# A change to a kernel

A Trainium2 kernel in raw Bass. Each change is traced through the code before it is run; then its result is given, and at the end why.

## The inputs

The reference program's inputs, by name, type and shape:

~~~text
x: float32 [8, 256, 256]
ctx_1024: float32 [8, 77, 256]
L0_attn_Wq: float32 [256, 16, 64]
L0_attn_Wkv_down: float32 [256, 64]
L0_attn_Wk_up: float32 [64, 16, 64]
L0_attn_Wv_up: float32 [64, 16, 64]
L0_attn_Wout: float32 [16, 64, 256]
L0_xattn_q_w: float32 [256, 256]
L0_xattn_q_b: float32 [256]
L0_xattn_kv_w: float32 [512, 256]
L0_xattn_kv_b: float32 [512]
L0_xattn_qn_w: float32 [16]
L0_xattn_qn_b: float32 [16]
L0_xattn_kn_w: float32 [16]
L0_xattn_kn_b: float32 [16]
L0_xattn_out_w: float32 [256, 256]
L0_xattn_out_b: float32 [256]
L0_ffn_gate_w: float32 [8, 256]
L0_ffn_w_gate: float32 [8, 1024, 256]
L0_ffn_w_up: float32 [8, 1024, 256]
L0_ffn_w_down: float32 [8, 256, 1024]
L1_attn_wq: float32 [256, 1024]
L1_attn_wk: float32 [256, 1024]
L1_attn_wv: float32 [256, 1024]
L1_attn_wo: float32 [1024, 256]
L1_attn_rel_emb: float32 [32, 16]
L1_xattn_Wq: float32 [256, 256]
L1_xattn_Wkv: float32 [512, 256]
L1_xattn_Wout: float32 [256, 256]
L1_xattn_bout: float32 [256]
L1_ffn_norm1_w: float32 [256]
L1_ffn_norm2_w: float32 [256]
L1_ffn_wq: float32 [256, 256]
L1_ffn_wk: float32 [256, 256]
L1_ffn_wv: float32 [256, 256]
L1_ffn_wo: float32 [256, 256]
L1_ffn_router_w: float32 [256, 8]
L1_ffn_sh_gate: float32 [256, 512]
L1_ffn_sh_up: float32 [256, 512]
L1_ffn_sh_down: float32 [512, 256]
L1_ffn_e_gate: float32 [8, 256, 512]
L1_ffn_e_up: float32 [8, 256, 512]
L1_ffn_e_down: float32 [8, 512, 256]
~~~

## The kernel

This version passes the check below. Parts that the changes do not touch are left out, as marked.

~~~python
from contextlib import ExitStack
import concourse.bass as bass
from concourse import mybir
F32 = mybir.dt.float32
F32R = mybir.dt.float32r
BF16 = mybir.dt.bfloat16
I32 = mybir.dt.int32
U32 = mybir.dt.uint32
ALU = mybir.AluOpType
ACT = mybir.ActivationFunctionType
AX_X = mybir.AxisListType.X
P = 128
# ... lines 13 to 17 left out
KD = D // P
# ... lines 19 to 41 left out
class Chain:
    def __init__(self, eng, sem, before):
        self.eng, self.sem, self.before, self.n = eng, sem, before, 0
# ... lines 45 to 47 left out
    def wait(self):
        self.eng.wait_ge(self.sem, self.before + self.n)
    def __call__(self, ins):
        self.done(ins)
        self.wait()
# ... lines 53 to 79 left out
def context_stage(nc, name, kind, consts, x_in, x_out, w, gate_w=None, aff=None):
# ... lines 81 to 93 left out
    with ExitStack() as ctx:
        def sb(n, shape, dt=F32):
            return ctx.enter_context(nc.sbuf_tensor(f"{name}_{n}", shape, dt))
        sem = Semaphores(nc, name)
# ... lines 98 to 732 left out
        def _(dve):
# ... lines 734 to 760 left out
            def set_tables():
# ... lines 762 to 773 left out
                wstep.wait()
# ... lines 775 to 845 left out
            def spread(b):
# ... lines 847 to 850 left out
                step.wait()
                for t in range(TT):
                    step.done(dve.bn_aggr(mv[:, t, :], stats[:, t, :]))
                step.wait()
# ... lines 855 to 970 left out
def narrow_stage(nc, name, kind, consts, x_in, x_out, w, extra_out=None):
# ... lines 972 to 985 left out
    with ExitStack() as ctx:
        def sb(n, shape, dt=F32):
            return ctx.enter_context(nc.sbuf_tensor(f"{name}_{n}", shape, dt))
        sem = Semaphores(nc, name)
# ... lines 990 to 1539 left out
        def _(dve):
# ... lines 1541 to 1545 left out
            def front_stats(b):
# ... lines 1547 to 1549 left out
                fstep.wait()
                for t in range(TT):
                    fstep.done(dve.bn_aggr(fmv[:, t, :], fstats[:, t, :]))
                fstep.wait()
# ... lines 1554 to 1577 left out
            if rope:
# ... lines 1579 to 1607 left out
                wstep.wait()
# ... lines 1609 to 1650 left out
            def spread(b):
# ... lines 1652 to 1656 left out
                step.wait()
                for t in range(TT):
                    step.done(dve.bn_aggr(mv[:, t, :], stats[:, t, :]))
                step.wait()
# ... lines 1661 to 1748 left out
def wide_stage(nc, name, kind, consts, x_in, x_out, w):
# ... lines 1750 to 1760 left out
    with ExitStack() as ctx:
# ... lines 1762 to 1766 left out
        sem = Semaphores(nc, name)
# ... lines 1768 to 2202 left out
        def _(dve):
# ... lines 2204 to 2245 left out
            def spread(b):
# ... lines 2247 to 2249 left out
                step.wait()
                for t in range(TT):
                    step.done(dve.bn_aggr(mv[:, t, :], stats[:, t, :]))
                step.wait()
# ... lines 2254 to 2293 left out
            else:
                dve.wait_ge(halves, 3)
                row_max(0)
                row_max(1)
            inverse(0)
            for g in range(G):
                b, p = divmod(g, NP)
                if g + 2 < G:
                    row_max(g + 2)
                if g + 1 < G:
                    inverse(g + 1)
                if g >= 2:
                    out_low(g - 2)
                if (b, p, 0) in SLOTS:
                    take(*ORDER[SLOTS[b, p, 0]])
                copy_turned(g)
                if (b, p, 1) in SLOTS:
                    take(*ORDER[SLOTS[b, p, 1]])
                if b and p == 3:
                    spread(b - 1)
                if b and p == 5:
                    finish(b - 1)
            out_low(G - 2)
            out_low(G - 1)
            take(("out",), B - 1)
            spread(B - 1)
            finish(B - 1)
def expert_choice_stage(nc, consts, x_in, x_out, a):
    ident = consts[0]
    E, I = 8, 1024
    K = S // E * 2
    SL = B * K
    ST = SL // P
    IC = I // P
    BE = B * E
    GR = NT // ST
    sums = nc.dram_tensor("ec_sums", [B * S, D], F32).ap()
    x_rows = x_in.rearrange("b p t d -> b t p d").rearrange("b t p d -> (b t p) d")
    shelf_life = ExitStack()
    shelf = shelf_life.enter_context(nc.sbuf_tensor("shelf", [P, 2 * 2 * KD * I], F32))
    with ExitStack() as ctx:
        def sb(n, shape, dt=F32):
            return ctx.enter_context(nc.sbuf_tensor(f"ec_{n}", shape, dt))
        aff = sb("aff", [P, TT, B, E])
        name, kind, held_in, held_out, held_w = consts[6].pop()
        context_stage(nc, name, kind, consts, held_in, held_out, held_w, a["L0_ffn_gate_w"], aff)
        sem = Semaphores(nc, "ec")
        ctx.callback(sem.close)
        xt = sb("x", [P, NT, D])
        acc = xt
        rowx = sb("rowx", [P, NT])
        work = sb("work", [BE, 2, S])
        top = sb("top", [BE, K])
        top_at = sb("top_at", [BE, K], U32)
        twice = sb("twice", [BE, 2, 2, K])
        batch_at = sb("batch_at", [P, BE])
        token = sb("token", [P, BE])
        token_at = sb("token_at", [P, ST, E], U32)
        share = sb("share", [P, ST, E])
        halves = sb("halves", [P, NT])
        xr = sb("xr", [P, 2, ST, D])
        wg, wu = (shelf[:, n * 2 * KD * I:(n + 1) * 2 * KD * I].rearrange("p (r c i) -> p r c i", r=2, c=KD) for n in range(2))
        wd = sb("wd", [P, 2, IC, D])
        wt = sb("wt", [P, 2, 2, KD, I], F32R)
        xs = sb("xs", [P, 2, KD, SL], F32R)
        sg = sb("sg", [P, 2, SL])
        hidden = sb("h", [P, 3, SL])
        hT = sb("hT", [P, 2, IC, SL], F32R)
        wdt = sb("wdt", [P, 2, IC, D], F32R)
        yk = sb("yk", [P, 2, ST, D])
        stats = sb("stats", [P, NT, 6])
        mv = sb("mv", [P, NT, 2])
        rstd = sb("rstd", [P, NT])
        shift = sb("shift", [P, NT])
        psG = ctx.enter_context(nc.psum_tensor("ec_psG", [P, 2, 512], F32))
        psU = ctx.enter_context(nc.psum_tensor("ec_psU", [P, 2, 512], F32))
        psX = ctx.enter_context(nc.psum_tensor("ec_psX", [P, 2, 512], F32))
        psA = ctx.enter_context(nc.psum_tensor("ec_psA", [P, 2, 512], F32))
        up_loaded, down_loaded = [sem("up_loaded0"), sem("up_loaded1")], [sem("down_loaded0"), sem("down_loaded1")]
        sums_set = sem("sums_set")
        aff_ready, affT_ready, made = sem("aff_ready"), sem("affT_ready"), sem("made")
        route, twice_ready, twice_turned, tokens_ready, shares_ready = (
            sem("route"), sem("twice_ready"), sem("twice_turned"), sem("tokens_ready"), sem("shares_ready"))
        rows_loaded = [sem("rows_loaded0"), sem("rows_loaded1")]
        x_turned, x_high, x_rest = sem("x_turned"), sem("x_high"), sem("x_rest")
        w_high, w_rest = sem("w_high"), sem("w_rest")
        d_high, d_rest = sem("d_high"), sem("d_rest")
        up_ready, silu_ready, h_ready = sem("up_ready"), sem("silu_ready"), sem("h_ready")
        h_high, h_rest = sem("h_high"), sem("h_rest")
        y_ready, y_taken, y_added = sem("y_ready"), sem("y_taken"), sem("y_added")
        last_added = [sem(f"last_added{s}") for s in range(ST)]
        sums_loaded = [sem(f"sums_loaded{s}") for s in range(ST)]
        ln_step, var_ready, rstd_ready, shift_ready = sem("ln_step"), sem("var_ready"), sem("rstd_ready"), sem("shift_ready")
        next_in = sem("next_in")
        out_ready, stored = sem("out_ready"), sem("stored")
        wg_d = a["L0_ffn_w_gate"].rearrange("e (c p) i -> e p c i", p=P)
        wu_d = a["L0_ffn_w_up"].rearrange("e (c p) i -> e p c i", p=P)
        wd_d = a["L0_ffn_w_down"].rearrange("e (c p) d -> e p c d", p=P)
        with nc.Block() as block:
            @block.sync
            def _(sp):
                def load_up(e):
                    sp.dma_start(wg[:, e % 2, :, :], wg_d[e, :, :, :]).then_inc(up_loaded[e % 2], 16)
                    sp.dma_start(wu[:, e % 2, :, :], wu_d[e, :, :, :]).then_inc(up_loaded[e % 2], 16)
                def load_down(e):
                    sp.dma_start(wd[:, e % 2, :, :], wd_d[e, :, :, :]).then_inc(down_loaded[e % 2], 16)
                load_up(0)
                sp.dma_start(sums.rearrange("(p r) d -> p (r d)", p=P), x_rows.rearrange("(p r) d -> p (r d)", p=P))\
                    .then_inc(sums_set, 16)
                load_down(0)
                sp.wait_ge(rows_loaded[0], 16 * ST)
                load_up(1)
                load_down(1)
                for e in range(2, E):
                    sp.wait_ge(w_rest, 2 * (e - 1))
                    load_up(e)
                    sp.wait_ge(y_ready, 2 * (e - 1))
                    load_down(e)
                sp.wait_ge(w_rest, 2 * E)
                for n, k in enumerate("qkvo"):
                    src = a["L1_attn_w" + k].rearrange("(c p) k -> p c k", p=P)
                    sp.dma_start(shelf[:, n * KD * I:(n + 1) * KD * I].rearrange("p (c k) -> p c k", c=src.shape[1]), src)\
                        .then_inc(next_in, 16)
                for s in range(ST):
                    sp.wait_ge(last_added[s], 16)
                    sp.dma_start(acc[:, GR * s:GR * (s + 1), :],
                                 sums[GR * s * P:GR * (s + 1) * P, :].rearrange("(t p) d -> p t d", p=P))\
                        .then_inc(sums_loaded[s], 16)
                for s in range(ST):
                    sp.wait_ge(out_ready, GR * (s + 1))
                    b = GR * s // TT
                    sp.dma_start(x_out[b:b + GR // TT, :, :, :].rearrange("b p t d -> p b t d"),
                                 acc[:, GR * s:GR * (s + 1), :].rearrange("p (b t) d -> p b t d", t=TT)).then_inc(stored, 16)
                sp.wait_ge(stored, 16 * ST)
                sp.wait_ge(next_in, 16 * 4)
            @block.gpsimd
            def _(pool):
                pool.iota(batch_at[:], pattern=[[S, B], [0, E]], base=0, channel_multiplier=0,
                          allow_small_or_imprecise_dtypes=True).then_inc(made, 1)
                pool.memset(halves[:], -0.5).then_inc(made, 1)
                pool.wait_ge(made, 2)
                def gather(e):
                    if e >= 2:
                        pool.wait_ge(x_turned, e - 1)
                    for s in range(ST):
                        pool.indirect_dma_start(xr[:, e % 2, s, :], None, x_rows,
                                                bass.IndirectOffsetOnAxis(ap=token_at[:, s, e:e + 1], axis=0))\
                            .then_inc(rows_loaded[e % 2], 16)
                def add(e):
                    if e:
                        pool.wait_ge(y_added, 16 * ST * e)
                    else:
                        pool.wait_ge(sums_set, 16)
                    for s in range(ST):
                        pool.wait_ge(y_taken, e * ST + s + 1)
                        pool.indirect_dma_start(sums, bass.IndirectOffsetOnAxis(ap=token_at[:, s, e:e + 1], axis=0),
                                                yk[:, e % 2, s, :], None, compute_op=ALU.add)\
                            .then_inc(y_added if e < E - 1 else last_added[s], 16)
                pool.wait_ge(tokens_ready, 2)
                gather(0)
                gather(1)
                for e in range(E):
                    add(e)
                    if e + 2 < E:
                        gather(e + 2)
                for s in range(ST):
                    pool.wait_ge(var_ready, s + 1)
                    at = slice(GR * s, GR * (s + 1))
                    pool.tensor_tensor(rstd[:, at], rstd[:, at], halves[:, at], ALU.pow).then_inc(rstd_ready, 1)
            @block.tensor
            def _(pe):
                def turn_rows(e):
                    pe.wait_ge(rows_loaded[e % 2], 16 * ST * (e // 2 + 1))
                    if e:
                        pe.wait_ge(x_rest, KD * e)
                    for c in range(KD):
                        for s in range(ST):
                            last = pe.transpose(psX[:, c, s * P:(s + 1) * P], xr[:, e % 2, s, c * P:(c + 1) * P], ident[:])
                    last.then_inc(x_turned, 1)
                def up(e, i):
                    if e or i >= 2:
                        pe.wait_ge(h_ready, e * IC + (i - 1))
                    for j, ps in enumerate((psG, psU)):
                        products = [(c, a, b) for c in range(KD) for a, b in ((0, 0), (0, 1), (1, 0))]
                        for n, (c, a, b) in enumerate(products):
                            last = pe.matmul(ps[:, i % 2, :], wt[:, a, j, c, i * P:(i + 1) * P], xs[:, b, c, :],
                                             start=(n == 0), stop=(n == len(products) - 1))
                    last.then_inc(up_ready, 1)
                def down(e):
                    pe.wait_ge(d_rest, e + 1)
                    for half in range(2):
                        if e:
                            pe.wait_ge(y_taken, (e - 1) * ST + 2 * half + 2)
                        for s in (2 * half, 2 * half + 1):
                            for i in range(IC):
                                if s == 0:
                                    pe.wait_ge(h_rest, e * IC + i + 1)
                                for n, (a, b) in enumerate(((0, 0), (0, 1), (1, 0))):
                                    last = pe.matmul(psA[:, half, s % 2 * D:(s % 2 + 1) * D], hT[:, a, i, s * P:(s + 1) * P],
                                                     wdt[:, b, i, :], start=(i + n == 0), stop=(i == IC - 1 and n == 2))
                        last.then_inc(y_ready, 1)
                pe.wait_ge(aff_ready, 1)
                for t in range(TT):
                    last = pe.transpose(psU[0:BE, 0, t * P:(t + 1) * P],
                                        aff[:, t, :, :].rearrange("p b e -> p (b e)"), ident[:])
                last.then_inc(affT_ready, 1)
                for j in range(2):
                    pe.wait_ge(twice_ready, j + 1)
                    pe.transpose(psU[:, 1 - j, 0:BE], twice[:, j, :, :].rearrange("p d k -> p (d k)"),
                                 ident[:BE, :BE]).then_inc(twice_turned, 1)
                turn_rows(0)
                for e in range(E):
                    pe.wait_ge(w_rest, 2 * e + 2)
                    pe.wait_ge(x_rest, KD * (e + 1))
                    if e == 0:
                        pe.wait_ge(shares_ready, 2)
                    for i in range(IC):
                        up(e, i)
                    if e + 1 < E:
                        turn_rows(e + 1)
                    down(e)
            @block.scalar
            def _(act):
                def weight_high(e):
                    act.wait_ge(up_loaded[e % 2], 32 * (e // 2 + 1))
                    for j, raw in enumerate((wg, wu)):
                        act.activation(wt[:, 0, j, :, :], raw[:, e % 2, :, :], ACT.Copy).then_inc(w_high, 1)
                def row_high(e):
                    act.wait_ge(x_turned, e + 1)
                    for c in range(KD):
                        act.activation(xs[:, 0, c, :], psX[:, c, :], ACT.Copy).then_inc(x_high, 1)
                def down_high(e):
                    act.wait_ge(down_loaded[e % 2], 16 * (e // 2 + 1))
                    if e:
                        act.wait_ge(y_ready, 2 * e)
                    act.activation(wdt[:, 0, :, :], wd[:, e % 2, :, :], ACT.Copy).then_inc(d_high, 1)
                def hidden_high(e, i):
                    act.wait_ge(h_ready, e * IC + i + 1)
                    if e:
                        act.wait_ge(y_ready, 2 * e)
                    act.activation(hT[:, 0, i, :], hidden[:, (e * IC + i) % 3, :], ACT.Copy).then_inc(h_high, 1)
                weight_high(0)
                row_high(0)
                for e in range(E):
                    for i in range(IC):
                        act.wait_ge(up_ready, e * IC + i + 1)
                        if e or i >= 2:
                            act.wait_ge(h_ready, e * IC + i - 1)
                        act.activation(sg[:, i % 2, :], psG[:, i % 2, :], ACT.Silu).then_inc(silu_ready, 1)
                        if i:
                            hidden_high(e, i - 1)
                        if i == 3:
                            down_high(e)
                    hidden_high(e, IC - 1)
                    if e + 1 < E:
                        row_high(e + 1)
                        weight_high(e + 1)
                    if e >= 2:
                        act.wait_ge(y_added, 16 * ST * (e - 1))
                    for s in range(ST):
                        act.wait_ge(y_ready, 2 * e + s // 2 + 1)
                        act.activation(yk[:, e % 2, s, :], psA[:, s // 2, s % 2 * D:(s % 2 + 1) * D], ACT.Copy,
                                       scale=share[:, s, e:e + 1]).then_inc(y_taken, 1)
                for s in range(ST):
                    act.wait_ge(shift_ready, s + 1)
                    for t in range(GR * s, GR * (s + 1)):
                        act.activation(acc[:, t, :], acc[:, t, :], ACT.Identity, bias=shift[:, t:t + 1],
                                       scale=rstd[:, t:t + 1]).then_inc(out_ready, 1)
            @block.vector
            def _(dve):
                ch = Chain(dve, route, 0)
                def weight_rest(e):
                    for j, raw in enumerate((wg, wu)):
                        dve.wait_ge(w_high, 2 * e + j + 1)
                        dve.tensor_tensor(wt[:, 1, j, :, :], raw[:, e % 2, :, :], wt[:, 0, j, :, :], ALU.subtract)\
                            .then_inc(w_rest, 1)
                def down_rest(e):
                    dve.wait_ge(d_high, e + 1)
                    dve.tensor_tensor(wdt[:, 1, :, :], wd[:, e % 2, :, :], wdt[:, 0, :, :], ALU.subtract).then_inc(d_rest, 1)
                def hidden_rest(e, i):
                    dve.wait_ge(h_high, e * IC + i + 1)
                    dve.tensor_tensor(hT[:, 1, i, :], hidden[:, (e * IC + i) % 3, :], hT[:, 0, i, :], ALU.subtract).then_inc(h_rest, 1)
                def row_rest(e):
                    for c in range(KD):
                        dve.wait_ge(x_high, KD * e + c + 1)
                        dve.tensor_tensor(xs[:, 1, c, :], psX[:, c, :], xs[:, 0, c, :], ALU.subtract).then_inc(x_rest, 1)
                dve.wait_ge(made, 2)
                flat = aff[:].rearrange("p t b e -> p (t b) e")
                ch(dve.tensor_reduce(rowx[:], flat, AX_X, ALU.add))
                ch(dve.reciprocal(rowx[:], rowx[:]))
                dve.tensor_tensor(flat, flat, bcast(rowx[:], 2, E), ALU.mult).then_inc(aff_ready, 1)
                dve.wait_ge(affT_ready, 1)
                ch(dve.tensor_copy(work[:, 0, :], psU[0:BE, 0, 0:S]))
                for r in range(K // 8):
# ... lines 2588 to 2594 stand in the diff
                ch(dve.tensor_tensor(token[:], psU[:, 1, 0:BE], batch_at[:], ALU.add))
                for h in range(2):
                    at = slice(h * K, (h + 1) * K)
                    dve.tensor_copy(token_at[at, :, :], token[at, :].rearrange("p (s h e) -> p s h e", h=2, e=E)[:, :, h, :])\
                        .then_inc(tokens_ready, 1)
                dve.wait_ge(twice_turned, 2)
                for h in range(2):
                    at = slice(h * K, (h + 1) * K)
# ... lines 2603 to 2608 stand in the diff
                    for i in range(IC):
                        dve.wait_ge(silu_ready, e * IC + i + 1)
                        if e or i >= 3:
                            dve.wait_ge(h_rest, e * IC + i - 2)
                        dve.tensor_tensor(hidden[:, (e * IC + i) % 3, :], sg[:, i % 2, :], psU[:, i % 2, :], ALU.mult).then_inc(h_ready, 1)
                        if i:
                            hidden_rest(e, i - 1)
                        if i == 4:
                            down_rest(e)
                    hidden_rest(e, IC - 1)
                    if e + 1 < E:
                        row_rest(e + 1)
                        weight_rest(e + 1)
                def center(s):
                    at = slice(GR * s, GR * (s + 1))
                    dve.wait_ge(rstd_ready, s + 1)
                    dve.scalar_tensor_tensor(out=shift[:, at], in0=mv[:, at, 0], scalar=-1.0, in1=rstd[:, at],
                                             op0=ALU.mult, op1=ALU.mult).then_inc(shift_ready, 1)
                step = Chain(dve, ln_step, 0)
                for s in range(ST):
                    at = slice(GR * s, GR * (s + 1))
                    dve.wait_ge(sums_loaded[s], 16)
                    for t in range(GR * s, GR * (s + 1)):
                        step.done(dve.bn_stats(stats[:, t, :], acc[:, t, :]))
                    step.wait()
                    for t in range(GR * s, GR * (s + 1)):
                        step.done(dve.bn_aggr(mv[:, t, :], stats[:, t, :]))
                    step.wait()
                    dve.tensor_scalar(rstd[:, at], mv[:, at, 1], LN_EPS, None, ALU.add).then_inc(var_ready, 1)
                    if s:
                        center(s - 1)
                center(ST - 1)
    consts[6].append((shelf_life, shelf))
def moe_stage(nc, consts, x_in, base_in, x_out, a):
    ident, blank, rows, sums = consts[0], consts[3], consts[4], consts[5]
    E, F, K = 8, 512, 2
    FC = F // P
    KT = K * NT
    NR = rows.shape[0] // P
    NG = NT + NR
    RX, RY = 6, 3
    GR = 4
    with ExitStack() as ctx:
        def sb(n, shape, dt=F32):
            return ctx.enter_context(nc.sbuf_tensor(f"moe_{n}", shape, dt))
        sem = Semaphores(nc, "moe")
        ctx.callback(sem.close)
        wts = sb("wts", [P, E + 1, 3, KD * F])
        router = sb("router", [P, KD, E])
        hx = sb("hx", [P, NT, ROW])
        with nc.sbuf_tensor("moe_xT", [P, NT, KD, P], F32) as xT:
            pass
        wt_in_xT = sb("wt_in_xT", [P, 2, 2, KD * F], F32R)
        wt = [sb("wt", [P, 2, 2, KD * F], F32R), wt_in_xT]
        acc = sb("acc", [P, NT, D])
        xg = sb("xg", [P, RX, ROW])
        xs = sb("xs", [P, 2, 2, KD * P], F32R)
        h = sb("h", [P, F])
        hT = sb("hT", [P, 2, FC, P])
        y = sb("y", [P, RY, D])
        below = sb("below", [P, P])
        every = sb("every", [P, P])
        iota = sb("iota", [P, E])
        fill = sb("fill", [P, 16])
        nth = sb("nth", [1, NR])
        keep = sb("keep", [P, E, KT])
        euler = sb("euler", [P, NT])
        halves = sb("halves", [P, NT])
        pr = sb("pr", [P, NT, E])
        rest = sb("rest", [P, NT, E])
        cand = sb("cand", [P, NT, E])
        hot = sb("hot", [P, K, NT, E])
        r1 = sb("r1", [P, NT])
        top = sb("top", [P, K, NT])
        first = sb("first", [P, NT])
        weight = sb("weight", [P, K, NT])
        total = sb("total", [P, E, KT])
        upto = sb("upto", [P, E, KT])
        over = sb("over", [P, E, 16])
        tiles = sb("tiles", [P, E])
# ... lines 2689 to 2727 left out
        with nc.Block() as block:
            @block.sync
            def _(sp):
# ... lines 2731 to 2758 left out
                for k in range(K):
# ... lines 2760 to 2778 left out
            def _(pool):
# ... lines 2780 to 2802 left out
                for k in range(K):
# ... lines 2804 to 2993 left out
            def _(dve):
                ch = Chain(dve, route, 0)
                lg = psR[:, 0:NT * E].rearrange("p (t e) -> p t e", e=E)
                def probabilities():
# ... lines 2998 to 3000 left out
                    ch(dve.tensor_reduce(r1[:], lg, AX_X, ALU.max, negate=True))
                    dve.tensor_tensor(pr[:], lg, bcast(r1[:], 2, E), ALU.add).then_inc(shifted, 1)
                    dve.wait_ge(exps, 1)
                    ch(dve.tensor_reduce(r1[:], pr[:], AX_X, ALU.add))
                    ch(dve.reciprocal(r1[:], r1[:]))
                    ch(dve.tensor_tensor(pr[:], pr[:], bcast(r1[:], 2, E), ALU.mult))
                def choose(k, src):
                    ch(dve.tensor_reduce(top[:, k, :], src[:], AX_X, ALU.max))
                    ch(dve.tensor_tensor(cand[:], src[:], bcast(top[:, k, :], 2, E), ALU.is_lt))
                    ch(dve.scalar_tensor_tensor(out=cand[:], in0=cand[:], scalar=64.0, in1=bcast(iota[:], 1, NT),
                                                op0=ALU.mult, op1=ALU.add))
                    ch(dve.tensor_reduce(first[:], cand[:], AX_X, ALU.min))
# ... lines 3013 to 3015 left out
                    else:
                        ch(last)
                        ch(dve.scalar_tensor_tensor(out=rest[:], in0=hot[:, 0, :, :], scalar=-2.0, in1=pr[:],
# ... lines 3019 to 3021 left out
                def combine():
                    dve.wait_ge(gap_exp, 1)
                    ch(dve.tensor_scalar(r1[:], weight[:, 1, :], 1.0, None, ALU.add))
                    ch(dve.reciprocal(weight[:, 0, :], r1[:]))
                    dve.tensor_tensor(weight[:, 1, :], weight[:, 1, :], weight[:, 0, :], ALU.mult).then_inc(weights_ready, 1)
                def counts():
                    dve.wait_ge(ranks_ready, 1)
                    ch(dve.tensor_copy(total[:], psR[:, KT * E:2 * KT * E].rearrange("p (n e) -> p e n", e=E)))
                    ch(dve.tensor_tensor_scan(upto[:].rearrange("p e n -> p (e n)"), keep[:].rearrange("p e n -> p (e n)"),
                                              total[:].rearrange("p e n -> p (e n)"), 0.0, ALU.mult, ALU.add))
                    ch(dve.tensor_tensor(over[:], bcast(upto[:, :, KT - 1], 2, 16), bcast(fill[:], 1, E), ALU.is_gt))
                    ch(dve.tensor_reduce(tiles[:], over[:], AX_X, ALU.add))
                    ch(dve.tensor_tensor_scan(tiles_upto[:], every[:, 0:E], tiles[:], 0.0, ALU.mult, ALU.add))
                    ch(dve.tensor_tensor(begin[:], tiles_upto[:], tiles[:], ALU.subtract))
                def places():
                    ch(dve.tensor_tensor(upto[:], upto[:], total[:], ALU.subtract))
                    ch(dve.tensor_scalar(begin[:], begin[:], float(P), None, ALU.mult))
                    ch(dve.tensor_tensor(upto[:], upto[:], bcast(begin[:], 2, KT), ALU.add))
                    ch(dve.tensor_tensor(place[:], psR[:, 0:KT * E].rearrange("p (n e) -> p n e", e=E),
                                         upto[:].rearrange("p e n -> p n e"), ALU.add))
                    ch(dve.tensor_tensor(place[:], place[:], hot[:].rearrange("p k t e -> p (k t) e"), ALU.mult))
                    ch(dve.tensor_reduce(place_sum[:], place[:], AX_X, ALU.add))
                    dve.tensor_copy(place_at[:], place_sum[:]).then_inc(place_ready, 1)
                def owners():
                    ch(dve.tensor_tensor(passed[:], bcast(tiles_upto[0:1, :], 1, NR), bcast(nth[:], 2, E), ALU.is_le))
                    ch(dve.tensor_reduce(owner[:], passed[:], AX_X, ALU.add))
                    ch(dve.tensor_scalar(owner[:], owner[:], float(E - 1), None, ALU.min))
# ... lines 3049 to 3125 left out
                for n in range(NT // GR):
# ... lines 3127 to 3130 left out
                    step.wait()
                    for t in range(GR * n, GR * (n + 1)):
                        step.done(dve.bn_aggr(mv[:, t, :], stats[:, t, :]))
                    step.wait()
# ... lines 3135 to 3214 left out
~~~

## The check

Each version is built for the chip and then run in the instruction-level simulator with its race detector on. The run must end, and the outputs must be finite and agree with the reference within bounds. A version can fail by a data race, a semaphore race, a deadlock, NaN or inf, wrong values, a read of memory that it has not written, or a refusal by the build. The simulator fills memory that was never written with NaN and refuses most reads of bytes that still belong to an earlier tile.

## Change 1, to the kernel above

~~~diff
--- before.py
+++ after.py
@@ -2588,7 +2588,9 @@
                     best = top[:, 8 * r:8 * (r + 1)]
                     ch(dve.max(best, work[:, r % 2, :]))
                     ch.done(dve.max_index(top_at[:, 8 * r:8 * (r + 1)], best, work[:, r % 2, :]))
-                    ch(dve.match_replace(work[:, 1 - r % 2, :], best, work[:, r % 2, :], -1.0))
+                    if r < K // 8 - 1:
+                        ch(dve.match_replace(work[:, 1 - r % 2, :], best, work[:, r % 2, :], -1.0))
+                ch.wait()
                 dve.tensor_copy(twice[:, 0, :, :], bcast(top_at[:], 1, 2)).then_inc(twice_ready, 1)
                 dve.tensor_copy(twice[:, 1, :, :], bcast(top[:], 1, 2)).then_inc(twice_ready, 1)
                 dve.wait_ge(twice_turned, 1)
@@ -2603,6 +2605,7 @@
                     dve.tensor_copy(share[at, :, :],
                                     psU[at, 0, 0:BE].rearrange("p (s h e) -> p s h e", h=2, e=E)[:, :, h, :])\
                         .then_inc(shares_ready, 1)
+                dve.wait_ge(rows_loaded[0], 16)
                 weight_rest(0)
                 row_rest(0)
                 for e in range(E):
~~~

### Trace

1. The diff, in order.
 - Hunk 1a: `dve.match_replace(work[:, 1 - r % 2, :], ...)` now runs only for `r < K // 8 - 1`. It touches `work`, `best`, and the chain `ch` on semaphore `route`.
 - Hunk 1b: a `ch.wait()` after the round loop, before the two copies into `twice`.
 - Hunk 2: `dve.wait_ge(rows_loaded[0], 16)` on the vector queue before `weight_rest(0)`. It touches semaphore `rows_loaded[0]` only.

2. Sizes first. `twice[:, j, :, :]` gives 2*K columns that transpose onto psU's 128 partitions and is sliced by `slice(h * K, (h + 1) * K)`, which fits K = 64. With `K = S // E * 2` and E = 8, S = 256. `xs[:, 1, c, :]` is SL wide against 512 columns of `psX[:, c, :]`, so SL = 512, B = 8, ST = SL // P = 4. Rounds: K // 8 = 8, r = 0..7.

3. Hunk 1a, rounds by hand.
 - r = 0: max and max_index read `work[:, 0]`, match_replace writes `work[:, 1]`.
 - r = 3: reads half 1, writes half 0.
 - r = 6: reads half 0, writes half 1.
 - r = 7: max and max_index read half 1, and the replace that would write half 0 is skipped.
 Does anything read half 0 after r = 7? The lines that follow read `top_at`, `top`, `psU`, `batch_at`, `token` and others; none names `work`. The skipped result was dead, so values are unchanged.

4. Hunk 1b. In the old loop the wait inside `ch(match_replace)` also covered the max_index that had only `ch.done`. For r = 7 that wait is gone. Can `dve.tensor_copy(twice[:, 0, :, :], bcast(top_at[:], 1, 2))` then read the last eight columns of `top_at` stale? The Trainium skill's VectorE page says that the drain does not make a same-engine read-after-write safe, so a wait is needed. `ch.wait()` is `wait_ge(self.sem, self.before + self.n)`, and the count includes everything passed to `done` (its body is left out, but `__call__` uses it the same way). The wait therefore includes the r = 7 max_index. `top` was already waited for by `ch(dve.max(...))`. Covered.

5. Does the shorter chain upset another waiter on `route`? In this stage's printed blocks only `Chain(dve, route, 0)` uses it, and the next `ch(...)` for `token` counts from the reduced n. Increments and expected values move together.

6. Hunk 2: who raises `rows_loaded[0]`? `gather(e)` with e even: `for s in range(ST)` issues four indirect DMAs, each `.then_inc(rows_loaded[e % 2], 16)`. gather(0) brings it from 0 to 64; gather(2) takes it to 128, and so on. Nothing waits between the four issues.

7. Can the new wait hang? gather(0) needs `tokens_ready` at 2, which the vector queue raises before this line. The four loads need nothing from the vector engine afterwards, so the value reaches 64 and the wait ends.

8. Can gather(2) add to the count while the wait is open? On the pool it follows `add(0)`, which needs `y_taken` 1, hence `y_ready`, hence `down(0)` with `d_rest` at 1, from `down_rest(0)` after the new wait. That increment is ordered later.

9. What does a value of 16 mean among gather(0)'s four loads? The DMA page of the Trainium skill says that a transfer's 16 increments come from separate SDMA engines finishing independently, and that two in-flight DMAs sharing one semaphore can meet an intermediate threshold with mixed increments. So 16 may be load s = 0 complete, or several +1s from loads 0, 1, 2 and 3 together. Different increments can meet this wait.

10. Do the other waits on it have that trait? `sp.wait_ge(rows_loaded[0], 16 * ST)` waits for 64, and `pe.wait_ge(rows_loaded[e % 2], 16 * ST * (e // 2 + 1))` waits for 64, 128 and so on: full totals, needing every issued increment. Where a single DMA's finish matters, the code has one semaphore each, as `last_added[s]` and `sums_loaded[s]`. The new threshold is the one partial total.

11. Does the ambiguity corrupt data? `weight_rest` reads `wg`, `wu` and `wt`, gated by `w_high`; `row_rest` reads `psX` and `xs`, gated by `x_high`. Neither touches `xr`. So there is no data race and no wrong value; the fault is in the semaphore itself.

12. Weighing: hunk 1 is sound, its riskiest read being `top_at`, closed by `ch.wait()`. Hunk 2 places a wait for 16 on a semaphore that four unordered DMAs raise to 64, on every schedule. The forecast is that the race detector reports a semaphore race at that wait. The remaining doubt is whether the detector treats the pool's DMAs as ordered.

Verdict before the run: it fails with a semaphore race (chance of passing: 13 in 100).

### Result

The version failed with a semaphore race.

~~~text
SemaphoreRace: DVE (I-11084) waits for semaphore $115 ec_rows_loaded0 >= 16, which can be met by Pool (I-8453) (incremented it to 16) and also by Pool (I-8462) (incremented it to 64): on hardware the wait may pass after either.
~~~

## Trying a fix

Step 9 found it: the DVE wait for `ec_rows_loaded0 >= 16` sits among the four increments of `gather(0)`, which end at 64, so the Pool DMA that ends at 16 and the one that ends at 64 can each meet it. The wait has to ask for the full total, `16 * ST`, as the sync queue does.

~~~diff
--- before.py
+++ after.py
@@ -2606,5 +2606,5 @@
                                     psU[at, 0, 0:BE].rearrange("p (s h e) -> p s h e", h=2, e=E)[:, :, h, :])\
                         .then_inc(shares_ready, 1)
-                dve.wait_ge(rows_loaded[0], 16)
+                dve.wait_ge(rows_loaded[0], 16 * ST)
                 weight_rest(0)
                 row_rest(0)
~~~

At 64 every increment of `gather(0)` is needed, so no subset can meet the wait. The next increments, from `gather(2)`, follow `add(0)`, which needs `y_taken` and so `down_rest(0)`, ordered after this wait. The wait ends, because `gather(0)` needs only `tokens_ready`, raised earlier on the vector queue. The remaining risk is a fault in the first hunk that the message hid; its `ch.wait()` appears to cover the last `max_index`. Chance of passing: 93 in 100.

The patched version passed the check.

The run confirms that a wait for `16 * ST` raises no race in the simulator; the patched version was not run on a chip. The patch cures the fault. It orders `weight_rest(0)` after all four loads of `gather(0)`. The forecast's "needs only `tokens_ready`" is false: `pool.wait_ge(made, 2)` stands before `gather(0)` too, met by the pool's own `iota` and `memset`. No run tested hunk 1 alone, but the patched version contains it and passed.

## Why change 1 failed

The deciding rule is in the Trainium skill's DMA page: the engines finish independently, and increments of in-flight DMAs that share a semaphore can fill a threshold before a given DMA has landed. Before the change, the tensor queue's wait for the full total already protected `row_rest`, which comes behind `x_turned`; `weight_rest` uses nothing of the gathered rows.

On a chip the wait could pass early, but the code after it does no damage: `weight_rest` and `row_rest` do not read `xr`, and are gated by `w_high` and `x_high`, the latter behind `x_turned` and the full total of 64. Only the checker objects; a chip run is not run.

The trace in hindsight. The forecast before the run of change 1 was right. Steps 9 and 10 decided it, and both hold. Steps 4 and 5 rested partly on the left-out body of `done`. The result settles step 12's doubt: the detector does not take the completions of the pool's loads as ordered. The trace named no second fault, and none showed in the patched version, which keeps the shortened `match_replace` loop and its `ch.wait()`; that supports steps 3 to 5 in the simulator.

To carry over. When a change adds a wait on a semaphore that several in-flight DMAs raise, check every increment that the threshold does not count: it is safe when it is ordered after the wait, or after the increments that the wait counts, and it races when it is ordered after neither. Among DMAs in flight together a partial total identifies no single DMA. Wait for their full total, or give a DMA its own semaphore where its finish alone matters.
